# Causal linear attention followed by a top-8 mixture of experts

A Trainium2 kernel in Tile, and a series of changes to it. Each change is traced through the code, then its result is given.

The kernel first walks 2048 tokens in four blocks of 512: each block is normalised, transposed into `xT` and projected per group into keys and queries with a rotary embedding and a positive feature map. `attend` handles chunks of 128 tokens in two halves of 64, with TensorE computing scores, state increments and outputs in PSUM, VectorE masking and scaling, and a running `state` per group; the denominators take a trip through the DRAM tiles `recip`. `output`, `route` and `list_further` add the residual, pick eight of 64 experts per token and list tokens per expert in DRAM slots. A second phase gathers the listed rows, runs the 32 real experts with streamed weights, and scatters the results into `acc` and `out`. Pools with fixed slot counts hold all on-chip data; a slot is reused only after every accessor of its earlier tile is done, and generated semaphores order the engines and DMAs.

## The inputs

The reference program's inputs, by name, type and shape:

~~~text
L0_attn_x: float32 [1, 2048, 512]
L0_attn_Wq: float32 [2048, 512]
L0_attn_Wk: float32 [512, 512]
L0_attn_Wv: float32 [512, 512]
L0_attn_Wo: float32 [512, 2048]
L0_ffn_w_cls: float32 [64, 512]
L0_ffn_bias: float32 [64]
L0_ffn_w_gate_up: float32 [32, 512, 512]
L0_ffn_w_down: float32 [32, 256, 512]
~~~

## The kernel

This version passes the check below.

~~~python
from contextlib import ExitStack
import concourse.bass as bass
import concourse.tile as tile
from concourse import mybir
from concourse.bass import ts
from concourse.masks import make_identity
from concourse._compat import with_exitstack
F32 = mybir.dt.float32
I32 = mybir.dt.int32
BF16 = mybir.dt.bfloat16
AF = mybir.ActivationFunctionType
ALU = mybir.AluOpType
AX = mybir.AxisListType
PSUM = bass.MemoryType.PSUM
DRAM = bass.MemoryType.DRAM
P = 128
S = 2048
D = 512
H = 16
G = 4
R = H // G
T = 64
HD = 128
SB = 512
NSB = S // SB
NC = SB // P
KD = D // P
E = 32
EZ = 64
TOPK = 8
CAP = 256
Q = 4
NQ = E // Q
SL = P // Q
C2 = SL + P
NCOL = NQ + 2 * E
FI = 256
NU = 10
AHEAD_W = 5
SCALE = 1.5
BIG = 16384.0
NONE = 4096
LISTED = S // P - 2
NS = P * NCOL
XW = D + E
XR = S + P
@with_exitstack
def linattn_moe(
    ctx: ExitStack,
    tc: tile.TileContext,
    x: bass.AP,
    wqT: bass.AP,
    wkT: bass.AP,
    wvT: bass.AP,
    woT: bass.AP,
    wcT: bass.AP,
    bias: bass.AP,
    wgu: bass.AP,
    wdn: bass.AP,
    cosT: bass.AP,
    sinT: bass.AP,
    out: bass.AP,
):
    nc = tc.nc
    dram = ctx.enter_context(tc.tile_pool(name="dram", bufs=1, space=DRAM))
    const = ctx.enter_context(tc.tile_pool(name="const", bufs=1))
    rows = dram.tile([XR, XW], F32, name="rows")
    acc = dram.tile([XR, D], F32, name="acc")
    slots = [dram.tile([NS, 1], I32, name=f"slots{k}") for k in range(TOPK)]
    recip = [[dram.tile([R, SL, P], F32, name=f"recip_{sb}_{g}") for g in range(G)] for sb in range(NSB)]
    ident = const.tile([P, P], F32, name="ident")
    make_identity(nc, ident)
    causal = const.tile([P, T], F32, name="causal")
    before = const.tile([P, P], F32, name="before")
    nc.gpsimd.memset(before, 1.0)
    nc.gpsimd.affine_select(
        out=before, in_=before, compare_op=ALU.is_gt, fill=0.0, base=0,
        pattern=[[1, P]], channel_multiplier=-1,
    )
    ones = const.tile([P, P], F32, name="ones")
    nc.gpsimd.memset(ones, 1.0)
    pick = const.tile([P, NC, SL], F32, name="pick")
    nc.gpsimd.memset(pick, 0.0)
    for c in range(NC):
        nc.gpsimd.memset(pick[:, c, c : c + 1], 1.0)
    zend = const.tile([P, G], F32, name="zend")
    mhalf = const.tile([P, NC], F32, name="mhalf")
    nc.gpsimd.memset(mhalf, -0.5)
    off_e = const.tile([P, E], F32, name="off_e")
    nc.gpsimd.iota(off_e, pattern=[[-1, NQ], [-SL * NCOL, Q]], base=int(BIG), channel_multiplier=0,
                   allow_small_or_imprecise_dtypes=True)
    off_2 = const.tile([P, E], F32, name="off_2")
    nc.gpsimd.iota(off_2, pattern=[[1 - 2 * Q, NQ], [SL * NCOL - 2, Q]], base=SL * NCOL - NQ,
                   channel_multiplier=0, allow_small_or_imprecise_dtypes=True)
    places = const.tile([P, SL], F32, name="places")
    nc.gpsimd.iota(places, pattern=[[1, SL]], base=0, channel_multiplier=0,
                   allow_small_or_imprecise_dtypes=True)
    tok2 = const.tile([P, S // P, 2], BF16, name="tok2")
    nc.gpsimd.iota(tok2[:, :, 0], pattern=[[0, S // P]], base=0, channel_multiplier=1,
                   allow_small_or_imprecise_dtypes=True)
    nc.gpsimd.iota(tok2[:, :, 1], pattern=[[1, S // P]], base=-NONE // P, channel_multiplier=0,
                   allow_small_or_imprecise_dtypes=True)
    held = const.tile([P, NQ, 2], F32, name="held")
    nc.gpsimd.memset(held, 0.0)
    nobody_f = const.tile([P, NQ], F32, name="nobody_f")
    nc.gpsimd.iota(nobody_f, pattern=[[0, NQ]], base=S, channel_multiplier=1,
                   allow_small_or_imprecise_dtypes=True)
    bits = const.tile([P, E // 2], F32, name="bits")
    nc.gpsimd.memset(bits[:, 0:1], 1.0)
    for i in (1, 2, 4, 8):
        nc.gpsimd.tensor_scalar(bits[:, i : 2 * i], bits[:, :i], float(2 ** i), None, ALU.mult)
    mine = const.tile([P, Q], F32, name="mine")
    nc.gpsimd.memset(mine, 0.0)
    for j in range(Q):
        nc.gpsimd.memset(mine[ts(j, SL), j : j + 1], 1.0)
    tok = const.tile([P, S // P], I32, name="tok")
    nc.gpsimd.iota(tok, pattern=[[P, S // P]], base=0, channel_multiplier=1)
    nobody = const.tile([P, NCOL], I32, name="nobody")
    nc.gpsimd.iota(nobody, pattern=[[0, NCOL]], base=S, channel_multiplier=1)
    selcum = const.tile([P, E], F32, name="selcum")
    nc.gpsimd.memset(selcum, 0.0)
    bias_r = const.tile([P, EZ], F32, name="bias_r")
    wc = const.tile([P, KD, EZ], F32, name="wc")
    idx = const.tile([P, 2 * E], I32, name="idx")
    idx_8b = const.tile([P, TOPK, NQ], I32, name="idx_8b")
    idx_m_f = const.tile([P, NQ], F32, name="idx_m_f")
    ai_last = const.tile([P, TOPK], I32, name="ai_last")
    flags = const.tile([P, 4], I32, name="flags")
    slots_v = [t.rearrange("(p j) o -> p (j o)", p=P) for t in slots]
    units = ctx.enter_context(tc.tile_pool(name="units", bufs=NU))
    weights = {}
    more_units = []
    def load_pair(i):
        home = units if i % 5 < 3 else more_units[0]
        tag = "unit" if home is units else "more"
        for e in (2 * i, 2 * i + 1):
            gu = home.tile([P, KD, 2, FI // P, P], F32, tag=tag, name=f"gu_{e}")
            nc.sync.dma_start(out=gu.rearrange("p k a c f -> p k (a c f)"),
                              in_=wgu[e].rearrange("(k p) f -> p k f", p=P))
            weights[e] = gu
        dn = home.tile([P, 2, FI // P, D], F32, tag=tag, name=f"dn_{i}")
        for j in range(2):
            nc.sync.dma_start(out=dn[:, j], in_=wdn[2 * i + j].rearrange("(k p) f -> p k f", p=P))
            weights[2 * i + j] = weights[2 * i + j], dn[:, j]
    def list_further(ch, ai):
        for k in range(TOPK):
            nc.gpsimd.indirect_dma_start(
                out=slots[k][:, :],
                out_offset=bass.IndirectOffsetOnAxis(ap=ai[:, k : k + 1], axis=0),
                in_=tok[:, ch : ch + 1],
                in_offset=None,
                bounds_check=NS - 1,
                oob_is_err=False,
            )
    with ExitStack() as ph:
        wts = ph.enter_context(tc.tile_pool(name="wts", bufs=1))
        blk = ph.enter_context(tc.tile_pool(name="blk", bufs=2))
        xnp = ph.enter_context(tc.tile_pool(name="xnp", bufs=1))
        qkp = ph.enter_context(tc.tile_pool(name="qkp", bufs=2))
        zp = ph.enter_context(tc.tile_pool(name="zp", bufs=1))
        rdp = ph.enter_context(tc.tile_pool(name="rdp", bufs=NC - 1))
        rowp = ph.enter_context(tc.tile_pool(name="rowp", bufs=NC))
        vap = ph.enter_context(tc.tile_pool(name="vap", bufs=NC))
        otp = ph.enter_context(tc.tile_pool(name="otp", bufs=G))
        stp = ph.enter_context(tc.tile_pool(name="stp", bufs=2))
        tmp = ph.enter_context(tc.tile_pool(name="tmp", bufs=2))
        sml = ph.enter_context(tc.tile_pool(name="sml", bufs=2))
        p_tr = ph.enter_context(tc.tile_pool(name="p_tr", bufs=1, space=PSUM))
        p_pj = ph.enter_context(tc.tile_pool(name="p_pj", bufs=2, space=PSUM))
        p_sc = ph.enter_context(tc.tile_pool(name="p_sc", bufs=2, space=PSUM))
        p_o = ph.enter_context(tc.tile_pool(name="p_o", bufs=1, space=PSUM))
        p_ms = ph.enter_context(tc.tile_pool(name="p_ms", bufs=1, space=PSUM))
        def load_row(ch, use):
            t = rowp.tile([P, D], F32, tag="row", name=f"x{use}_{ch}")
            nc.sync.dma_start(out=t, in_=x[ts(ch, P), :])
            return t
        def load_block(sb):
            xs = [load_row(sb * NC + c, "n") for c in range(NC)]
            if sb == 0:
                first_weights()
            cs = blk.tile([P, SB], F32, tag="cs", name=f"cs_{sb}")
            nc.sync.dma_start(out=cs, in_=cosT[:, ts(sb, SB)])
            sn = blk.tile([P, SB], F32, tag="sn", name=f"sn_{sb}")
            nc.sync.dma_start(out=sn, in_=sinT[:, ts(sb, SB)])
            return xs, cs, sn
        wk = units.tile([P, KD, G * HD], F32, tag="unit", name="wk")
        wv = units.tile([P, KD, G * HD], F32, tag="unit", name="wv")
        wq = [units.tile([P, KD, R * HD], F32, tag="unit", name=f"wq_{g}") for g in range(G)]
        wo = [units.tile([P, R, D], F32, tag="unit", name=f"wo_{g}") for g in range(G)]
        def first_weights():
            nc.sync.dma_start(out=wk, in_=wkT.rearrange("(k p) o -> p k o", p=P))
            nc.sync.dma_start(out=wq[0], in_=wqT[:, ts(0, R * HD)].rearrange("(k p) o -> p k o", p=P))
        upto = tmp.tile([P, P], F32, tag="qz", name="upto")
        nc.gpsimd.memset(upto, 1.0)
        nc.gpsimd.affine_select(
            out=upto, in_=upto, compare_op=ALU.is_ge, fill=0.0, base=0,
            pattern=[[1, P]], channel_multiplier=-1,
        )
        for a in range(P // T):
            nc.gpsimd.tensor_copy(causal[ts(a, T)], upto[ts(a, T), ts(a, T)])
        blocks = {0: load_block(0)}
        nc.sync.dma_start(out=wv, in_=wvT.rearrange("(k p) o -> p k o", p=P))
        for g in range(1, G):
            nc.sync.dma_start(out=wq[g], in_=wqT[:, ts(g, R * HD)].rearrange("(k p) o -> p k o", p=P))
        for g in range(G):
            nc.sync.dma_start(out=wo[g], in_=woT[ts(g, R * HD), :].rearrange("(h p) o -> p h o", p=P))
        nc.sync.dma_start(out=wc, in_=wcT.rearrange("(k p) o -> p k o", p=P))
        nc.sync.dma_start(out=bias_r, in_=bias.to_broadcast([P, EZ]))
        def rstd_of(var, n, name):
            v = sml.tile([P, n], F32, tag=f"lnv{n}", name=f"lnv_{name}")
            nc.vector.tensor_scalar(v, var, 1e-5, None, ALU.add)
            r = sml.tile([P, n], F32, tag=f"lnr{n}", name=f"lnr_{name}")
            rstd_of.last = nc.gpsimd.tensor_tensor(r, v, mhalf[:, :n], ALU.pow)
            return r
        def norm_block(sb):
            xs, _, _ = blocks[sb]
            mv = sml.tile([P, NC, 2], F32, tag="mv4", name=f"mv_{sb}")
            for c in range(NC):
                st = sml.tile([P, 6], F32, tag="st", name=f"st_{sb}_{c}")
                nc.vector.bn_stats(st, xs[c])
                nc.vector.bn_aggr(mv[:, c, :], st)
            rstd = rstd_of(mv[:, :, 1], NC, f"{sb}")
            xT = xnp.tile([P, KD, SB], F32, tag="xT", name=f"xT_{sb}")
            for c in range(NC):
                xn = xs[c]
                nc.vector.tensor_scalar(
                    xn, xn, mv[:, c, 0:1], rstd[:, c : c + 1], ALU.subtract, ALU.mult
                )
                pt = p_tr.tile([P, KD, P], F32, tag="tr", name=f"pxt_{sb}_{c}")
                for k in range(KD):
                    nc.tensor.transpose(pt[:, k, :], xn[:, ts(k, P)], ident)
                nc.scalar.copy(xT[:, :, ts(c, P)], pt)
            return xT
        def values(sb, c, xT):
            pv = p_pj.tile([P, G, HD], F32, tag="pj", name=f"pv_{sb}_{c}")
            pvf = pv.rearrange("p g d -> p (g d)")
            for k in range(KD):
                nc.tensor.matmul(pvf, lhsT=xT[:, k, ts(c, P)], rhs=wv[:, k, :],
                                 start=(k == 0), stop=(k == KD - 1))
            va = vap.tile([P, G, HD], F32, tag="va", name=f"va_{sb}_{c}")
            nc.scalar.copy(va, pv)
            return va
        def rope_feature(dst, ps, sb, name):
            _, cs, sn = blocks[sb]
            b = tmp.tile([P, SB], F32, tag="rb", name=f"rb_{name}")
            hh = HD // 2
            nc.vector.tensor_tensor(dst, ps, cs, ALU.mult)
            nc.vector.tensor_tensor(b[:hh], ps[hh:], sn[hh:], ALU.mult)
            nc.vector.tensor_tensor(b[hh:], ps[:hh], sn[:hh], ALU.mult)
            nc.vector.tensor_tensor(dst, dst, b, ALU.add)
            nc.vector.tensor_scalar(b, dst, 0.0, None, ALU.min)
            nc.scalar.activation(b, b, AF.Exp)
            nc.vector.scalar_tensor_tensor(dst, dst, 0.0, b, ALU.max, ALU.add)
        def project(sb, g, xT):
            kT = qkp.tile([P, SB], F32, tag="kT", name=f"kT_{sb}_{g}")
            pk = p_pj.tile([P, SB], F32, tag="pj", name=f"pk_{sb}_{g}")
            for k in range(KD):
                nc.tensor.matmul(pk, lhsT=wk[:, k, ts(g, HD)], rhs=xT[:, k, :],
                                 start=(k == 0), stop=(k == KD - 1))
            rope_feature(kT, pk, sb, f"k{sb}_{g}")
            zT = zp.tile([P, SB], F32, tag="zT", name=f"zT_{sb}_{g}")
            nc.vector.tensor_tensor_scan(zT, ones[:, 0:1].to_broadcast([P, SB]), kT,
                                         zend[:, g : g + 1] if sb else 0.0, ALU.mult, ALU.add)
            if sb < NSB - 1:
                nc.scalar.copy(zend[:, g : g + 1], zT[:, SB - 1 :])
            qT = qkp.tile([P, R, SB], F32, tag="qT", name=f"qT_{sb}_{g}")
            for r in range(R):
                pq = p_pj.tile([P, SB], F32, tag="pj", name=f"pq_{sb}_{g}_{r}")
                for k in range(KD):
                    nc.tensor.matmul(pq, lhsT=wq[g][:, k, ts(r, HD)], rhs=xT[:, k, :],
                                     start=(k == 0), stop=(k == KD - 1))
                rope_feature(qT[:, r, :], pq, sb, f"q{sb}_{g}_{r}")
            pd = p_ms.tile([P, P], F32, tag="ms", name=f"pd_{sb}_{g}")
            for c in range(NC):
                cc = ts(c, P)
                qz = tmp.tile([P, R, P], F32, tag="qz", name=f"qz_{sb}_{g}_{c}")
                nc.vector.tensor_tensor(qz, qT[:, :, cc], zT[:, cc].unsqueeze(1).to_broadcast([P, R, P]),
                                        ALU.mult)
                for r in range(R):
                    nc.tensor.matmul(pd[ts(r, SL)], lhsT=pick[:, c, :], rhs=qz[:, r, :],
                                     start=(c == 0), stop=(c == NC - 1))
            rd = sml.tile([P, P], F32, tag="rd", name=f"rd_{sb}_{g}", bufs=1)
            nc.vector.tensor_scalar(rd, pd, 1e-6, None, ALU.add)
            nc.vector.reciprocal(rd, rd)
            nc.sync.dma_start(out=recip[sb][g].rearrange("r m t -> (r m) t"), in_=rd)
            rds = []
            for c in range(NC):
                t = rdp.tile([P, R, P], F32, tag="rds", name=f"rds_{sb}_{g}_{c}")
                nc.sync.dma_start(out=t, in_=recip[sb][g][:, c, :].unsqueeze(0).to_broadcast([P, R, P]))
                rds.append(t)
            pk = p_tr.tile([P, NC, HD], F32, tag="tr", name=f"pk_{sb}_{g}")
            for c in range(NC):
                nc.tensor.transpose(pk[:, c, :], kT[:, ts(c, P)], ident)
            kk = tmp.tile([P, NC, HD], F32, tag="kk", name=f"kk_{sb}_{g}", bufs=1)
            nc.scalar.copy(kk, pk)
            return kT, qT, rds, kk
        state = [None] * G
        def attend(sb, g, c, proj, va, oT):
            kT, qT, rds, kk = proj
            n = f"{sb}_{g}_{c}"
            cc = ts(c, P)
            halves = range(P // T)
            half = [slice(c * P + a * T, c * P + (a + 1) * T) for a in halves]
            old = state[g]
            psk = p_sc.tile([P, R * T + 2 * HD], F32, tag="sc", name=f"psk_{n}")
            psc = psk[:, : R * T].rearrange("p (r t) -> p r t", r=R)
            pst = psk[:, R * T :].rearrange("p (a d) -> p a d", a=2)
            for a in halves:
                nc.tensor.matmul(psc[ts(a, T)], lhsT=kT[:, half[a]], rhs=qT[:, :, half[a]],
                                 start=True, stop=True)
            n_new = 2 if sb < NSB - 1 or c < NC - 1 else 1
            for a in range(n_new):
                to = slice(0, (a + 1) * T)
                nc.tensor.matmul(pst[:, a], lhsT=kk[to, c], rhs=va[to, g, :], start=True, stop=True)
            new = stp.tile([P, 2, HD], F32, tag=f"st{g}", name=f"state_{n}")
            if old is None:
                nc.vector.tensor_copy(new, pst)
            else:
                nc.vector.tensor_tensor(new[:, :n_new], pst[:, :n_new],
                                        old[:, 1:].to_broadcast([P, n_new, HD]), ALU.add)
            state[g] = new
            at = tmp.tile([P, R, T], F32, tag="at", name=f"at_{n}")
            nc.vector.tensor_tensor(at, psc, causal.unsqueeze(1).to_broadcast([P, R, T]), ALU.mult)
            pos = []
            for a in halves:
                po = p_o.tile([P, R, T], F32, tag=f"o{a}", name=f"po_{n}_{a}")
                before_half = (old[:, 1] if old is not None else None, new[:, 0])[a]
                if before_half is not None:
                    nc.tensor.matmul(po, lhsT=before_half, rhs=qT[:, :, half[a]], start=True, stop=False)
                pos.append((po, before_half is None))
            for a, (po, first) in enumerate(pos):
                nc.tensor.matmul(po, lhsT=va[ts(a, T), g, :], rhs=at[ts(a, T)], start=first, stop=True)
            for a, (po, first) in enumerate(pos):
                nc.vector.tensor_tensor(oT[:, :, half[a]], po, rds[c][:, :, ts(a, T)], ALU.mult)
        def output(sb, c, oTs, between=None):
            ch = sb * NC + c
            x1 = load_row(ch, "1")
            px = p_pj.tile([P, D], F32, tag="pj", name=f"px_{ch}")
            for h in range(H):
                if between is not None and h == H // 2:
                    between()
                nc.tensor.matmul(px, lhsT=oTs[h // R][:, h % R, ts(c, P)], rhs=wo[h // R][:, h % R, :],
                                 start=(h == 0), stop=(h == H - 1))
            nc.vector.tensor_tensor(x1, px, x1, ALU.add)
            nc.scalar.dma_start(out=acc[ts(ch, P), :], in_=x1)
            st = sml.tile([P, 6], F32, tag="st", name=f"st2_{ch}")
            nc.vector.bn_stats(st, x1)
            mv = sml.tile([P, 2], F32, tag="mv", name=f"mv2_{ch}")
            nc.vector.bn_aggr(mv, st)
            rstd = rstd_of(mv[:, 1:2], 1, f"2_{ch}")
            xw = tmp.tile([P, XW], F32, tag="xw", name=f"xw_{ch}")
            nc.vector.tensor_scalar(xw[:, :D], x1, mv[:, 0:1], rstd, ALU.subtract, ALU.mult)
            return xw
        def route(ch, xw):
            pt = p_tr.tile([P, KD, P], F32, tag="tr", name=f"prt_{ch}")
            for k in range(KD):
                nc.tensor.transpose(pt[:, k, :], xw[:, ts(k, P)], ident)
            xrT = tmp.tile([P, KD, P], F32, tag="qz", name=f"xrT_{ch}")
            nc.scalar.copy(xrT, pt)
            pl = p_ms.tile([P, EZ], F32, tag="ms", name=f"pl_{ch}")
            for k in range(KD):
                nc.tensor.matmul(pl, lhsT=xrT[:, k, :], rhs=wc[:, k, :],
                                 start=(k == 0), stop=(k == KD - 1))
            nmx = sml.tile([P, 1], F32, tag="nmx", name=f"nmx_{ch}")
            nc.vector.tensor_reduce(nmx, pl, AX.X, ALU.max, negate=True)
            sc = sml.tile([P, EZ], F32, tag="scr", name=f"scr_{ch}")
            nc.scalar.activation(sc, pl, AF.Exp, bias=nmx)
            sm = sml.tile([P, 1], F32, tag="sm", name=f"sm_{ch}")
            nc.vector.tensor_reduce(sm, sc, AX.X, ALU.add)
            nc.vector.reciprocal(sm, sm)
            nc.vector.tensor_scalar(sc, sc, sm, None, ALU.mult)
            sb_ = sml.tile([P, EZ], F32, tag="sbias", name=f"sbias_{ch}")
            nc.vector.tensor_tensor(sb_, sc, bias_r, ALU.add)
            t8 = sml.tile([P, TOPK], F32, tag="t8", name=f"t8_{ch}")
            nc.vector.max(out=t8, in_=sb_)
            rest = sml.tile([P, EZ], F32, tag="rest", name=f"rest_{ch}")
            nc.vector.match_replace(out=rest, in_to_replace=t8, in_values=sb_, imm_value=-3.0e38)
            sel = sml.tile([P, EZ], F32, tag="sel", name=f"sel_{ch}")
            nc.vector.tensor_tensor(sel, sb_, rest, ALU.not_equal)
            nc.vector.tensor_tensor(sc, sc, sel, ALU.mult)
            ws = sml.tile([P, 1], F32, tag="ws", name=f"ws_{ch}")
            nc.vector.tensor_reduce(ws, sc, AX.X, ALU.add)
            nc.vector.tensor_scalar(ws, ws, 1e-20, None, ALU.add)
            nc.vector.reciprocal(ws, ws)
            nc.vector.tensor_scalar(sc, sc, ws, SCALE, ALU.mult, ALU.mult)
            wz = sml.tile([P, 1], F32, tag="wz", name=f"wz_{ch}")
            nc.vector.tensor_reduce(wz, sc[:, E:], AX.X, ALU.add)
            nc.vector.tensor_scalar(wz, wz, 1.0, None, ALU.add)
            nc.vector.tensor_scalar(xw[:, D:], sc[:, :E], wz, None, ALU.mult)
            nc.scalar.dma_start(out=rows[ts(ch, P), :], in_=xw)
            pp = p_ms.tile([P, E], F32, tag="ms", name=f"pp_{ch}")
            nc.tensor.matmul(pp, lhsT=before, rhs=sel[:, :E], start=True, stop=False)
            nc.tensor.matmul(pp, lhsT=ones, rhs=selcum, start=False, stop=True)
            nc.vector.tensor_tensor(selcum, selcum, sel[:, :E], ALU.add)
            pos = sml.tile([P, E], F32, tag="pos", name=f"pos_{ch}")
            nc.vector.tensor_copy(pos, pp)
            if ch >= LISTED:
                free = sml.tile([P, E], F32, tag="hi", name=f"free_{ch}")
                nc.vector.tensor_scalar(free, sel[:, :E], -float(NONE), float(NONE), ALU.mult, ALU.add)
                nc.vector.tensor_tensor(free, pos, free, ALU.add)
                here = tmp.tile([P, E, SL], BF16, tag="rb", name=f"here_{ch}")
                ph_ = p_ms.tile([P, NQ, 2], F32, tag="ms", name=f"ph_{ch}")
                for i in range(2):
                    es = slice(i * E // 2, (i + 1) * E // 2)
                    nc.vector.tensor_tensor(here[:, es],
                                            free[:, es].unsqueeze(2).to_broadcast([P, E // 2, SL]),
                                            places.unsqueeze(1).to_broadcast([P, E // 2, SL]), ALU.is_equal)
                    for q in range(i * NQ // 2, (i + 1) * NQ // 2):
                        nc.tensor.matmul(ph_[:, q, :],
                                         lhsT=here[:, Q * q : Q * (q + 1), :].rearrange("p e s -> p (e s)"),
                                         rhs=tok2[:, ch, :], start=True, stop=True)
                nc.vector.tensor_tensor(held, held, ph_, ALU.add)
            hi = sml.tile([P, E], F32, tag="hi", name=f"hi_{ch}")
            nc.vector.tensor_scalar(hi, pos, float(C2), float(P * NCOL - 1), ALU.is_ge, ALU.mult)
            mi = sml.tile([P, E], F32, tag="mi", name=f"mi_{ch}")
            nc.vector.scalar_tensor_tensor(mi, pos, float(SL), off_2, ALU.is_ge, ALU.mult)
            ad = sml.tile([P, E], F32, tag="ad", name=f"ad_{ch}")
            nc.vector.scalar_tensor_tensor(ad, pos, -float(NCOL), off_e, ALU.mult, ALU.add)
            nc.vector.tensor_tensor(hi, hi, mi, ALU.add)
            nc.vector.tensor_tensor(ad, ad, hi, ALU.add)
            ok = sml.tile([P, E], F32, tag="ok", name=f"ok_{ch}")
            nc.vector.scalar_tensor_tensor(ok, pos, float(CAP), sel[:, :E], ALU.is_lt, ALU.mult)
            nc.vector.tensor_tensor(ad, ad, ok, ALU.mult)
            a8 = sml.tile([P, TOPK], F32, tag="a8", name=f"a8_{ch}")
            nc.vector.max(out=a8, in_=ad)
            ai = ai_last
            if ch < S // P - 1:
                ai = sml.tile([P, TOPK], I32, tag="ai", name=f"ai_{ch}")
            nc.vector.tensor_scalar(ai, a8, -1.0, BIG, ALU.mult, ALU.add)
            return ch, ai
        def route_and_list(ch, xw):
            list_further(*route(ch, xw))
        xTs = {0: norm_block(0)}
        for t in slots_v:
            nc.gpsimd.dma_start(out=t, in_=nobody)
        zeros = tmp.tile([P, XW], F32, tag="xw", name="zeros")
        nc.gpsimd.memset(zeros, 0.0)
        nc.gpsimd.dma_start(out=rows[S:XR, :], in_=zeros)
        nc.gpsimd.dma_start(out=acc[S:XR, :], in_=zeros[:, :D])
        projs = {(0, 0): project(0, 0, xTs[0])}
        oTs = {}
        waiting = []
        for sb in range(NSB):
            last = sb == NSB - 1
            if not last:
                blocks[sb + 1] = load_block(sb + 1)
            for g in range(G):
                if g == 0:
                    vas = [values(sb, c, xTs[sb]) for c in range(NC)]
                if g + 1 < G:
                    projs[sb, g + 1] = project(sb, g + 1, xTs[sb])
                elif not last:
                    xTs[sb + 1] = norm_block(sb + 1)
                    projs[sb + 1, 0] = project(sb + 1, 0, xTs[sb + 1])
                if last and g == G - 1:
                    for i in range(2):
                        load_pair(i)
                oT = otp.tile([P, R, SB], F32, tag="oT", name=f"oT_{sb}_{g}")
                oTs[sb, g] = oT
                for c in range(NC):
                    attend(sb, g, c, projs[sb, g], vas[c], oT)
                    if g == G - 1:
                        if c != 1 and waiting:
                            route_and_list(*waiting.pop(0))
                        if c >= 1:
                            waiting.append((sb * NC + c - 1,
                                            output(sb, c - 1, [oTs[sb, i] for i in range(G)])))
            listed = []
            if last:
                for k in range(TOPK):
                    nc.sync.dma_start(out=idx_8b[:, k, :], in_=slots_v[k][:, :NQ])
                idx_m = sml.tile([P, NQ], I32, tag="idx_m", name="idx_m", bufs=1)
                nc.vector.tensor_reduce(idx_m, idx_8b.rearrange("p k c -> p c k"), AX.X, ALU.min)
                nc.vector.tensor_copy(idx_m_f, idx_m)
            xw = output(sb, NC - 1, [oTs[sb, i] for i in range(G)],
                        (lambda: listed.append(route(*waiting.pop(0)))) if last else None)
            with tc.issue_after(rstd_of.last.ins):
                for one in listed:
                    list_further(*one)
            while waiting:
                route_and_list(*waiting.pop(0))
            if last:
                route(sb * NC + NC - 1, xw)
            else:
                waiting.append((sb * NC + NC - 1, xw))
        pc = p_ms.tile([P, E], F32, tag="ms", name="pc")
        nc.tensor.matmul(pc, lhsT=ones, rhs=selcum, start=True, stop=True)
        big = sml.tile([P, 2, 2, E // 2], F32, tag="big", name="big")
        for i, n in enumerate((SL, C2)):
            nc.vector.tensor_scalar(big[:, i].rearrange("p a b -> p (a b)"), pc, float(n) + 0.5, None,
                                    ALU.is_ge)
        bigf = big.rearrange("p i a b -> p (i a) b")
        nc.vector.tensor_tensor(bigf, bigf, bits.unsqueeze(1).to_broadcast([P, 4, E // 2]), ALU.mult)
        bsum = sml.tile([P, 4], F32, tag="bsum", name="bsum")
        nc.vector.tensor_reduce(bsum, bigf, AX.X, ALU.add)
        nc.vector.tensor_copy(flags, bsum)
    more_units.append(ctx.enter_context(tc.tile_pool(name="more", bufs=6)))
    xgp = ctx.enter_context(tc.tile_pool(name="xgp", bufs=1))
    xep = ctx.enter_context(tc.tile_pool(name="xep", bufs=2))
    yp = ctx.enter_context(tc.tile_pool(name="yp", bufs=4))
    q_tr = ctx.enter_context(tc.tile_pool(name="q_tr", bufs=2, space=PSUM))
    q_gu = ctx.enter_context(tc.tile_pool(name="q_gu", bufs=2, space=PSUM))
    q_ta = ctx.enter_context(tc.tile_pool(name="q_ta", bufs=2, space=PSUM))
    q_y = ctx.enter_context(tc.tile_pool(name="q_y", bufs=2, space=PSUM))
    NF = FI // P
    M2 = CAP - C2
    EARLY = 3
    FIRST = 2
    AHEAD = Q
    idx8 = xgp.tile([P, TOPK, 2 * E], I32, name="idx8")
    idx_f = xgp.tile([P, NQ], F32, name="idx_f")
    idx_b = xgp.tile([P, NQ], I32, name="idx_b")
    idx_s = xgp.tile([P, NQ], I32, name="idx_s")
    same = xgp.tile([P, NQ, P], F32, name="same")
    _, words = nc.values_load_multi_w_load_instructions(
        flags[0:1, :], min_val=0, max_val=65535,
        skip_runtime_bounds_check_because="a sum of 16 different powers of two below 2^16",
    )
    def more(i, e):
        return (words[2 * i + e // 16] >> (e % 16)) & 1
    xg_b = [xgp.tile([P, XW], F32, name=f"xg_b{i}") for i in range(NQ)]
    xg_o = [xgp.tile([P, XW], F32, name=f"xg_o{i}") for i in range(AHEAD + 1)]
    xg_t = [xgp.tile([P, XW], F32, name=f"xg_t{i}") for i in range(AHEAD + 1)]
    for t in xg_o + xg_t:
        nc.scalar.mul(t, ident[:, 0:1].to_broadcast([P, XW]), 0.0)
    nc.vector.scalar_tensor_tensor(idx_f, held[:, :, 1], float(P), held[:, :, 0], ALU.mult, ALU.add)
    nc.vector.scalar_tensor_tensor(idx_f, idx_f, float(NONE), idx_m_f, ALU.add, ALU.min)
    nc.vector.tensor_copy(idx_b, idx_f)
    def find_same():
        dup = xep.tile([P, NQ], F32, tag="dup", name="dup")
        for i in range(NQ // Q):
            pr = q_tr.tile([P, Q, P], F32, tag="tr", name=f"pr_{i}")
            for j in range(Q):
                q = i * Q + j
                nc.tensor.matmul(pr[:, j, :], lhsT=idx_f[:, q : q + 1].to_broadcast([P, P]), rhs=ident,
                                 start=True, stop=True)
            qs = slice(i * Q, (i + 1) * Q)
            nc.vector.tensor_tensor(same[:, qs, :], pr, idx_f[:, qs].unsqueeze(2).to_broadcast([P, Q, P]),
                                    ALU.is_equal)
            later = yp.tile([P, Q, P], F32, tag="z", name=f"later_{i}", bufs=2)
            nc.vector.tensor_tensor(later, same[:, qs, :], before.unsqueeze(1).to_broadcast([P, Q, P]),
                                    ALU.mult)
            nc.vector.tensor_reduce(dup[:, qs], later, AX.X, ALU.max)
        row = xep.tile([P, NQ], F32, tag="row", name="row")
        nc.vector.tensor_tensor(row, nobody_f, idx_f, ALU.subtract)
        nc.vector.tensor_tensor(row, row, dup, ALU.mult)
        nc.vector.tensor_tensor(row, row, idx_f, ALU.add)
        nc.vector.tensor_copy(idx_s, row)
    def column(e, i):
        return idx[:, 2 * e + i : 2 * e + i + 1]
    def gather(t, i, n):
        return nc.gpsimd.indirect_dma_start(
            out=t,
            out_offset=None,
            in_=rows[:, :],
            in_offset=bass.IndirectOffsetOnAxis(ap=i, axis=0),
            bounds_check=n - 1,
            oob_is_err=False,
        )
    def gather_over(e):
        with tc.If(more(0, e)):
            gather(xg_o[e % (AHEAD + 1)], column(e, 0), S)
            gather(xg_t[e % (AHEAD + 1)], column(e, 1), S)
    def scatter(y, i):
        nc.gpsimd.indirect_dma_start(
            out=acc[:, :],
            out_offset=bass.IndirectOffsetOnAxis(ap=i, axis=0),
            in_=y,
            in_offset=None,
            bounds_check=XR - 1,
            compute_op=ALU.add,
        )
    def transposed(n, xg, xeT, m):
        pt = q_tr.tile([P, KD, P], F32, tag="tr", name=f"pe_{n}")
        for k in range(KD):
            nc.tensor.transpose(pt[:, k, :], xg[:, ts(k, P)], ident)
        nc.vector.tensor_copy(xeT, pt[:, :, :m])
    def group_up(q):
        xg = xg_b[q]
        xeT = xep.tile([P, KD, P], F32, tag="xeT_b", name=f"xeT_b{q}")
        transposed(f"b{q}", xg, xeT, P)
        wg = xep.tile([P, Q], F32, tag="wg", name=f"wg_{q}")
        nc.vector.tensor_tensor(wg, xg[:, D + Q * q : D + Q * (q + 1)], mine, ALU.mult)
        w = xep.tile([P, 1], F32, tag="w", name=f"w_{q}")
        nc.vector.tensor_reduce(w, wg, AX.X, ALU.add)
        acts = []
        for c in range(NF):
            pu = q_gu.tile([P, 2, P], F32, tag="gu", name=f"pu_b{q}_{c}")
            for k in range(KD):
                for j in range(Q):
                    nc.tensor.matmul(pu[ts(j, SL)], lhsT=xeT[:, k, ts(j, SL)],
                                     rhs=weights[Q * q + j][0][:, k, :, c, :],
                                     start=(k == 0), stop=(k == KD - 1))
            act = xep.tile([P, P], F32, tag=f"act_b{c}", name=f"act_b{q}_{c}")
            nc.scalar.activation(act, pu[:, 0, :], AF.Silu)
            nc.vector.scalar_tensor_tensor(act, act, w, pu[:, 1, :], ALU.mult, ALU.mult)
            acts.append(act)
        return acts
    def group_down(q, acts):
        py = q_y.tile([P, D], F32, tag="y", name=f"py_b{q}")
        for c, act in enumerate(acts):
            pa = q_ta.tile([P, P], F32, tag="ta", name=f"pa_{q}_{c}")
            nc.tensor.transpose(pa, act, ident)
            aT = xep.tile([P, P], F32, tag="aT_b", name=f"aT_b{q}_{c}")
            nc.scalar.copy(aT, pa)
            for j in range(Q):
                nc.tensor.matmul(py[ts(j, SL), :], lhsT=aT[:, ts(j, SL)], rhs=weights[Q * q + j][1][:, c, :],
                                 start=(c == 0), stop=(c == NF - 1))
        y = yp.tile([P, D], F32, tag="y", name=f"y_b{q}")
        nc.vector.tensor_copy(y, py)
        ps = q_y.tile([P, D], F32, tag="y", name=f"ps_{q}")
        nc.tensor.matmul(ps, lhsT=same[:, q, :], rhs=y, start=True, stop=True)
        z = yp.tile([P, D], F32, tag="z", name=f"z_{q}", bufs=2)
        if q < NQ - 1:
            nc.scalar.copy(z, ps)
            scatter(z, idx_s[:, q : q + 1])
        else:
            nc.vector.tensor_tensor(z, ps, so_far, ALU.add)
            last = nc.gpsimd.indirect_dma_start(
                out=out,
                out_offset=bass.IndirectOffsetOnAxis(ap=idx_s[:, q : q + 1], axis=0),
                in_=z,
                in_offset=None,
                bounds_check=S - 1,
                oob_is_err=False,
            )
            tc.add_manual_dep(last.ins, copied.ins.name,
                              mybir.DependencyInfo(mybir.DependencyClass.Sync, mybir.DependencyReason.DATA),
                              reason="rows of the output are written after the copy")
    def over(e, parts):
        n = f"{e}_{len(parts)}"
        m = sum(k for _, k in parts)
        xeT = xep.tile([P, KD, P + M2], F32, tag="xeT", name=f"xeT_{n}")
        at = 0
        for i, (xg, k) in enumerate(parts):
            transposed(f"{n}_{i}", xg, xeT[:, :, at : at + k], k)
            at += k
        aTs = []
        for c in range(NF):
            pu = q_gu.tile([P, 2, P + M2], F32, tag="gu", name=f"pu_{n}_{c}")
            for a in range(2):
                for k in range(KD):
                    nc.tensor.matmul(pu[:, a, :m], lhsT=weights[e][0][:, k, a, c, :], rhs=xeT[:, k, :m],
                                     start=(k == 0), stop=(k == KD - 1))
            aT = xep.tile([P, P + M2], F32, tag=f"aT{c}", name=f"aT_{n}_{c}")
            nc.scalar.activation(aT[:, :m], pu[:, 0, :m], AF.Silu)
            nc.vector.tensor_tensor(aT[:, :m], aT[:, :m], pu[:, 1, :m], ALU.mult)
            aTs.append(aT)
        at = 0
        pys = []
        for i, (xg, k) in enumerate(parts):
            pys.append(q_y.tile([P, D], F32, tag="y", name=f"py_{n}_{i}"))
        for c in range(NF):
            at = 0
            for py, (xg, k) in zip(pys, parts):
                nc.tensor.matmul(py[:k, :], lhsT=aTs[c][:, at : at + k], rhs=weights[e][1][:, c, :],
                                 start=(c == 0), stop=(c == NF - 1))
                at += k
        for i, (py, (xg, k)) in enumerate(zip(pys, parts)):
            y = yp.tile([P, D], F32, tag="y", name=f"y_{n}_{i}")
            if i:
                nc.vector.tensor_scalar(y[:k], py[:k], xg[:k, D + e : D + e + 1], None, ALU.mult)
            else:
                nc.scalar.mul(y[:k], py[:k], xg[:k, D + e : D + e + 1])
            scatter(y[:k], column(e, i)[:k])
    for i in range(2, AHEAD_W):
        load_pair(i)
    for q in range(EARLY):
        g = gather(xg_b[q], idx_b[:, q : q + 1], XR)
    with tc.issue_after(g.ins):
        list_further(S // P - 1, ai_last)
        for q in range(EARLY, NQ):
            gather(xg_b[q], idx_b[:, q : q + 1], XR)
    ahead = group_up(0)
    find_same()
    for q in range(FIRST):
        group_down(q, ahead)
        ahead = group_up(q + 1) if q + 1 < FIRST else None
    for k in range(TOPK):
        nc.scalar.dma_start(out=idx8[:, k, :], in_=slots_v[k][:, NQ:])
    nc.vector.tensor_reduce(idx, idx8.rearrange("p k c -> p c k"), AX.X, ALU.min)
    for e in range(AHEAD):
        gather_over(e)
    for q in range(NQ):
        if q < NQ - 1:
            for e in range(Q * q, E if q == NQ - 2 else Q * (q + 1)):
                if e + AHEAD < E:
                    gather_over(e + AHEAD)
                one = xg_o[e % (AHEAD + 1)], P
                two = xg_t[e % (AHEAD + 1)], M2
                with tc.If(more(0, e)):
                    with tc.If(more(1, e)) as cond:
                        over(e, [one, two])
                    with cond.Else():
                        over(e, [one])
        else:
            so_far = xg_o[0][:, :D]
            nc.gpsimd.indirect_dma_start(
                out=so_far,
                out_offset=None,
                in_=acc[:, :],
                in_offset=bass.IndirectOffsetOnAxis(ap=idx_b[:, q : q + 1], axis=0),
                bounds_check=XR - 1,
                oob_is_err=False,
            )
            copied = nc.sync.dma_start(out=out, in_=acc[:S, :])
        if ahead:
            group_down(q, ahead)
        for i in range(2 * q, 2 * q + 2):
            if i + AHEAD_W < E // 2:
                load_pair(i + AHEAD_W)
        if FIRST <= q + 1 < NQ:
            ahead = group_up(q + 1)
def _rope_tables():
    import numpy as np
    inv = np.float32(1.0) / np.power(
        np.float32(10000.0), np.arange(0, HD, 2, dtype=np.float32) / np.float32(HD)
    )
    freqs = np.outer(inv.astype(np.float32), np.arange(S, dtype=np.float32))
    cos, sin = np.cos(freqs), np.sin(freqs)
    return (
        np.ascontiguousarray(np.concatenate([cos, cos], 0), dtype=np.float32),
        np.ascontiguousarray(np.concatenate([sin, -sin], 0), dtype=np.float32),
    )
def kernel(**inputs):
    import numpy as np
    import concourse.bacc as bacc
    from concourse.bass_utils import run_bass_kernel_spmd
    given = {name: np.asarray(a) for name, a in inputs.items()}
    cosT, sinT = _rope_tables()
    arrays = {
        "x": given["L0_attn_x"].reshape(S, D),
        "wqT": given["L0_attn_Wq"].T,
        "wkT": given["L0_attn_Wk"].T,
        "wvT": given["L0_attn_Wv"].T,
        "woT": given["L0_attn_Wo"].T,
        "wcT": given["L0_ffn_w_cls"].T,
        "bias": given["L0_ffn_bias"].reshape(1, EZ),
        "wgu": given["L0_ffn_w_gate_up"],
        "wdn": given["L0_ffn_w_down"],
        "cosT": cosT,
        "sinT": sinT,
    }
    arrays = {f"in_{name}_dram": np.ascontiguousarray(a) for name, a in arrays.items()}
    nc = bacc.Bacc("TRN2", target_bir_lowering=False, num_devices=1)
    args = [
        nc.dram_tensor(name, a.shape, mybir.dt.from_np(a.dtype), kind="ExternalInput").ap()
        for name, a in arrays.items()
    ]
    args.append(nc.dram_tensor("out_0_dram", (S, D), F32, kind="ExternalOutput").ap())
    with tile.TileContext(nc) as tc:
        linattn_moe(tc, *args)
    r = run_bass_kernel_spmd(nc, [arrays], core_ids=[0])
    return r.results[0]["out_0_dram"].reshape(1, S, D)
~~~

## The check

Each version is built for the chip and then run in the instruction-level simulator with its race detector on. The run must end, and the outputs must be finite and agree with the reference within bounds. A version can fail by a data race (a PSUM bank conflict among them), a semaphore race, a deadlock, NaN or inf, wrong values, a read of memory that it has not written, or a refusal by the build. The simulator fills memory that was never written with NaN and refuses most reads of bytes that still belong to an earlier tile. Tile gives a tile its slot at its first write; tiles of one tag take their slots in the order in which the code first writes them, while other ready work may be reordered; a deadlock over slots is found when the kernel is built.

## Change 1, to the kernel above

~~~diff
--- before.py
+++ after.py
@@ -251,6 +251,13 @@
             nc.vector.tensor_scalar(b, dst, 0.0, None, ALU.min)
             nc.scalar.activation(b, b, AF.Exp)
             nc.vector.scalar_tensor_tensor(dst, dst, 0.0, b, ALU.max, ALU.add)
+        def by_token(sb, g, kT):
+            pk = p_tr.tile([P, NC, HD], F32, tag="tr", name=f"pk_{sb}_{g}")
+            for c in range(NC):
+                nc.tensor.transpose(pk[:, c, :], kT[:, ts(c, P)], ident)
+            kk = tmp.tile([P, NC, HD], F32, tag="kk", name=f"kk_{sb}_{g}", bufs=1)
+            nc.scalar.copy(kk, pk)
+            return kk
         def project(sb, g, xT):
             kT = qkp.tile([P, SB], F32, tag="kT", name=f"kT_{sb}_{g}")
             pk = p_pj.tile([P, SB], F32, tag="pj", name=f"pk_{sb}_{g}")
@@ -288,15 +295,10 @@
                 t = rdp.tile([P, R, P], F32, tag="rds", name=f"rds_{sb}_{g}_{c}")
                 nc.sync.dma_start(out=t, in_=recip[sb][g][:, c, :].unsqueeze(0).to_broadcast([P, R, P]))
                 rds.append(t)
-            pk = p_tr.tile([P, NC, HD], F32, tag="tr", name=f"pk_{sb}_{g}")
-            for c in range(NC):
-                nc.tensor.transpose(pk[:, c, :], kT[:, ts(c, P)], ident)
-            kk = tmp.tile([P, NC, HD], F32, tag="kk", name=f"kk_{sb}_{g}", bufs=1)
-            nc.scalar.copy(kk, pk)
-            return kT, qT, rds, kk
+            return kT, qT, rds
         state = [None] * G
-        def attend(sb, g, c, proj, va, oT):
-            kT, qT, rds, kk = proj
+        def attend(sb, g, c, proj, kk, va, oT):
+            kT, qT, rds = proj
             n = f"{sb}_{g}_{c}"
             cc = ts(c, P)
             halves = range(P // T)
@@ -457,8 +459,9 @@
                         load_pair(i)
                 oT = otp.tile([P, R, SB], F32, tag="oT", name=f"oT_{sb}_{g}")
                 oTs[sb, g] = oT
+                kk = by_token(sb, g, projs[sb, g][0])
                 for c in range(NC):
-                    attend(sb, g, c, projs[sb, g], vas[c], oT)
+                    attend(sb, g, c, projs[sb, g], kk, vas[c], oT)
                     if g == G - 1:
                         if c != 1 and waiting:
                             route_and_list(*waiting.pop(0))
~~~

The change moves the transposes of `kT` and the copy into `kk` from `project` into a new function `by_token`, which the main loop calls just before a group's `attend` calls. Two things are to be checked: whether `kT` still holds its group's keys in `qkp` when `by_token` reads it, and whether the single slots of `tr` and `kk` are released in an order that lets every later first write proceed.

`qkp` is opened with `bufs=2`. In iteration `g` the loop calls `project` for the following group, if there is one, then `by_token(sb, g, projs[sb, g][0])`, then the four `attend` calls. At `by_token` the two `kT` slots therefore hold group `g` and, where there is one, the following group. The next `kT` comes from the `project` of the next iteration and takes the slot of group `g`, which is released only after all its accessors, the transposes and `attend` among them. `by_token` reads its own group's keys.

The single `tr` slot serves `pxt_`, `pk_` and `prt_`, and one `nc.scalar.copy` frees each. The copy of `pk` needs the one `kk` slot, which the `pst` matmuls of the previous group's four `attend` calls free. Those stand earlier and use no later `tr` tile. The copy of `pxt_` waits for readers of the previous `xT`, which are `values` and `project` calls already written. The copy of `prt_` needs a `qz` slot, freed by earlier matmuls into `pd` or `pl`. Every wait behind these two slots leads to earlier code, so no circle forms.

Verdict: it passes the check.

Result: the version passed the check.

## Change 2, to the kernel above

~~~diff
--- before.py
+++ after.py
@@ -279,7 +279,7 @@
                 for r in range(R):
                     nc.tensor.matmul(pd[ts(r, SL)], lhsT=pick[:, c, :], rhs=qz[:, r, :],
                                      start=(c == 0), stop=(c == NC - 1))
-            rd = sml.tile([P, P], F32, tag="rd", name=f"rd_{sb}_{g}", bufs=1)
+            rd = sml.tile([P, P], F32, tag="rd", name=f"rd_{sb}_{g}")
             nc.vector.tensor_scalar(rd, pd, 1e-6, None, ALU.add)
             nc.vector.reciprocal(rd, rd)
             nc.sync.dma_start(out=recip[sb][g].rearrange("r m t -> (r m) t"), in_=rd)
~~~

The change drops `bufs=1` from the tile `rd` in `project`, so that tag takes the two slots that `sml` gives by default. Two things are to be checked: whether the pools open together with `sml` still fit in a partition of SBUF with the second `rd` slot, and whether each `rd` slot is rewritten only after its DMA into `recip` has read it.

Per partition, the pools opened before `sml` take, in KiB: `const` 5.25, `units` 80, `blk` 8, `xnp` 8, `qkp` 20, `zp` 2, `rdp` 6, `rowp` 8, `vap` 8, `otp` 32, `stp` 8 and `tmp` 16.25, together 201.5. In `sml` the other two-slot tags sum to 2400 bytes when each is padded to 32, `rd` is 512 bytes, and `idx_m` keeps one slot of 32. The pool now needs 2 x (2400 + 512) + 32 = 5856 bytes, or 5.72 KiB. The total is 207.22 KiB, and the Trainium skill (SBUF — State Buffer) gives about 208 KiB usable, so the pools fit.

Each `rd` tile has three accessors: the `tensor_scalar`, the `reciprocal` and the `nc.sync.dma_start` into `recip[sb][g]`. With two slots, the `tensor_scalar` of one `project` takes the slot from two calls earlier. The release of that tile depends on all three accessors, the completed DMA included. `recip` holds a separate DRAM tile for every `sb` and `g`, so the values stored there are not overwritten either.

Verdict: it passes the check.

Result: the version passed the check.

## Change 3, to the kernel above

~~~diff
--- before.py
+++ after.py
@@ -158,7 +158,7 @@
         xnp = ph.enter_context(tc.tile_pool(name="xnp", bufs=1))
         qkp = ph.enter_context(tc.tile_pool(name="qkp", bufs=2))
         zp = ph.enter_context(tc.tile_pool(name="zp", bufs=1))
-        rdp = ph.enter_context(tc.tile_pool(name="rdp", bufs=NC - 1))
+        rdp = ph.enter_context(tc.tile_pool(name="rdp", bufs=NC))
         rowp = ph.enter_context(tc.tile_pool(name="rowp", bufs=NC))
         vap = ph.enter_context(tc.tile_pool(name="vap", bufs=NC))
         otp = ph.enter_context(tc.tile_pool(name="otp", bufs=G))
~~~

The change raises the `rdp` pool from `NC - 1` slots to `NC`, so all four `rds` tiles of a group can be held at once. Two things are to be checked: whether each `rds` slot is refilled for a later group only after the `attend` that reads it, and whether the pools open together with `rdp` still fit in a partition of SBUF.

The last readers of an `rds` tile are the multiplies `nc.vector.tensor_tensor(oT[:, :, half[a]], po, rds[c][:, :, ts(a, T)], ALU.mult)` for both halves. With four slots, the tile for chunk `c` of the next group takes the slot of chunk `c` of this one. Its broadcast DMA is the first write and waits for the release that follows those multiplies. The refill order holds.

One `rds` tile is [P, R, P] in F32, 4 x 128 x 4 = 2 KiB per partition, so `rdp` grows from 6 to 8 KiB. In KiB, `const` takes 5.25, `units` 80, `blk` 8, `xnp` 8, `qkp` 20, `zp` 2, `rowp` 8, `vap` 8, `otp` 32, `stp` 8 and `tmp` 16.25. With `rdp` that is 203.5.

The Trainium skill (SBUF — State Buffer) gives about 208 KiB usable, which leaves about 4.5. `sml`, opened next, needs two slots of 2400 bytes plus 512 for `rd` and 32 for `idx_m`: 5344 bytes, or 5.22 KiB. It does not fit, and the build cannot place that pool.

Verdict: the build refuses it.

Result: the version was refused by the build.

~~~text
ValueError: Not enough space for pool "sml" with 5.21875 kb per partition, max_allocated=0 in MemoryType.SB. There was 4.34375 kb per partition left
  Pool allocated at kernel.py:167
  line 752, in kernel: linattn_moe(tc, *args)
~~~

## Change 4, to the kernel above

~~~diff
--- before.py
+++ after.py
@@ -158,7 +158,7 @@
         xnp = ph.enter_context(tc.tile_pool(name="xnp", bufs=1))
         qkp = ph.enter_context(tc.tile_pool(name="qkp", bufs=2))
         zp = ph.enter_context(tc.tile_pool(name="zp", bufs=1))
-        rdp = ph.enter_context(tc.tile_pool(name="rdp", bufs=NC - 1))
+        rdp = ph.enter_context(tc.tile_pool(name="rdp", bufs=NC))
         rowp = ph.enter_context(tc.tile_pool(name="rowp", bufs=NC))
         vap = ph.enter_context(tc.tile_pool(name="vap", bufs=NC))
         otp = ph.enter_context(tc.tile_pool(name="otp", bufs=G))
@@ -166,9 +166,10 @@
         tmp = ph.enter_context(tc.tile_pool(name="tmp", bufs=2))
         sml = ph.enter_context(tc.tile_pool(name="sml", bufs=2))
         p_tr = ph.enter_context(tc.tile_pool(name="p_tr", bufs=1, space=PSUM))
+        p_st = ph.enter_context(tc.tile_pool(name="p_st", bufs=1, space=PSUM))
         p_pj = ph.enter_context(tc.tile_pool(name="p_pj", bufs=2, space=PSUM))
-        p_sc = ph.enter_context(tc.tile_pool(name="p_sc", bufs=2, space=PSUM))
-        p_o = ph.enter_context(tc.tile_pool(name="p_o", bufs=1, space=PSUM))
+        p_sc = ph.enter_context(tc.tile_pool(name="p_sc", bufs=1, space=PSUM))
+        p_o = ph.enter_context(tc.tile_pool(name="p_o", bufs=2, space=PSUM))
         p_ms = ph.enter_context(tc.tile_pool(name="p_ms", bufs=1, space=PSUM))
         def load_row(ch, use):
             t = rowp.tile([P, D], F32, tag="row", name=f"x{use}_{ch}")
@@ -190,7 +191,7 @@
         def first_weights():
             nc.sync.dma_start(out=wk, in_=wkT.rearrange("(k p) o -> p k o", p=P))
             nc.sync.dma_start(out=wq[0], in_=wqT[:, ts(0, R * HD)].rearrange("(k p) o -> p k o", p=P))
-        upto = tmp.tile([P, P], F32, tag="qz", name="upto")
+        upto = tmp.tile([P, P], F32, tag="kk", name="upto")
         nc.gpsimd.memset(upto, 1.0)
         nc.gpsimd.affine_select(
             out=upto, in_=upto, compare_op=ALU.is_ge, fill=0.0, base=0,
@@ -288,30 +289,33 @@
                 t = rdp.tile([P, R, P], F32, tag="rds", name=f"rds_{sb}_{g}_{c}")
                 nc.sync.dma_start(out=t, in_=recip[sb][g][:, c, :].unsqueeze(0).to_broadcast([P, R, P]))
                 rds.append(t)
-            pk = p_tr.tile([P, NC, HD], F32, tag="tr", name=f"pk_{sb}_{g}")
-            for c in range(NC):
-                nc.tensor.transpose(pk[:, c, :], kT[:, ts(c, P)], ident)
-            kk = tmp.tile([P, NC, HD], F32, tag="kk", name=f"kk_{sb}_{g}", bufs=1)
-            nc.scalar.copy(kk, pk)
-            return kT, qT, rds, kk
+            return kT, qT, rds
         state = [None] * G
         def attend(sb, g, c, proj, va, oT):
-            kT, qT, rds, kk = proj
+            kT, qT, rds = proj
             n = f"{sb}_{g}_{c}"
             cc = ts(c, P)
             halves = range(P // T)
             half = [slice(c * P + a * T, c * P + (a + 1) * T) for a in halves]
-            old = state[g]
-            psk = p_sc.tile([P, R * T + 2 * HD], F32, tag="sc", name=f"psk_{n}")
+            psk = p_sc.tile([P, (R * T + HD)], F32, tag="sc", name=f"psk_{n}")
             psc = psk[:, : R * T].rearrange("p (r t) -> p r t", r=R)
-            pst = psk[:, R * T :].rearrange("p (a d) -> p a d", a=2)
             for a in halves:
                 nc.tensor.matmul(psc[ts(a, T)], lhsT=kT[:, half[a]], rhs=qT[:, :, half[a]],
                                  start=True, stop=True)
+            nc.tensor.transpose(psk[:, R * T :], kT[:, cc], ident)
+            at = tmp.tile([P, R, T], F32, tag="at", name=f"at_{n}")
+            nc.vector.tensor_tensor(at, psc, causal.unsqueeze(1).to_broadcast([P, R, T]), ALU.mult)
+            kk = tmp.tile([P, HD], F32, tag="kk", name=f"kk_{n}")
+            nc.scalar.copy(kk, psk[:, R * T :])
+            po = p_o.tile([P, P // T, R, T], F32, tag="o", name=f"po_{n}")
+            old = state[g]
+            if old is not None:
+                nc.tensor.matmul(po[:, 0], lhsT=old[:, 1], rhs=qT[:, :, half[0]], start=True, stop=False)
             n_new = 2 if sb < NSB - 1 or c < NC - 1 else 1
+            pst = p_st.tile([P, 2, HD], F32, tag="pst", name=f"pst_{n}")
             for a in range(n_new):
                 to = slice(0, (a + 1) * T)
-                nc.tensor.matmul(pst[:, a], lhsT=kk[to, c], rhs=va[to, g, :], start=True, stop=True)
+                nc.tensor.matmul(pst[:, a], lhsT=kk[to], rhs=va[to, g, :], start=True, stop=True)
             new = stp.tile([P, 2, HD], F32, tag=f"st{g}", name=f"state_{n}")
             if old is None:
                 nc.vector.tensor_copy(new, pst)
@@ -319,19 +323,12 @@
                 nc.vector.tensor_tensor(new[:, :n_new], pst[:, :n_new],
                                         old[:, 1:].to_broadcast([P, n_new, HD]), ALU.add)
             state[g] = new
-            at = tmp.tile([P, R, T], F32, tag="at", name=f"at_{n}")
-            nc.vector.tensor_tensor(at, psc, causal.unsqueeze(1).to_broadcast([P, R, T]), ALU.mult)
-            pos = []
+            nc.tensor.matmul(po[:, 1], lhsT=new[:, 0], rhs=qT[:, :, half[1]], start=(old is None), stop=False)
             for a in halves:
-                po = p_o.tile([P, R, T], F32, tag=f"o{a}", name=f"po_{n}_{a}")
-                before_half = (old[:, 1] if old is not None else None, new[:, 0])[a]
-                if before_half is not None:
-                    nc.tensor.matmul(po, lhsT=before_half, rhs=qT[:, :, half[a]], start=True, stop=False)
-                pos.append((po, before_half is None))
-            for a, (po, first) in enumerate(pos):
-                nc.tensor.matmul(po, lhsT=va[ts(a, T), g, :], rhs=at[ts(a, T)], start=first, stop=True)
-            for a, (po, first) in enumerate(pos):
-                nc.vector.tensor_tensor(oT[:, :, half[a]], po, rds[c][:, :, ts(a, T)], ALU.mult)
+                nc.tensor.matmul(po[:, a], lhsT=va[ts(a, T), g, :], rhs=at[ts(a, T)],
+                                 start=False, stop=(a == 1))
+            nc.vector.tensor_tensor(oT[:, :, cc].rearrange("p r (a t) -> p a r t", a=P // T), po,
+                                    rds[c].rearrange("p r (a t) -> p a r t", a=P // T), ALU.mult)
         def output(sb, c, oTs, between=None):
             ch = sb * NC + c
             x1 = load_row(ch, "1")
~~~

The change transposes keys per chunk inside `attend`, moves `pst` to its own pool, joins both output halves in one `po` tile, and resizes `rdp`, `p_sc`, `p_o` and `kk`. Two things are to be checked: whether the `start` flags make each half of `po` begin afresh and keep its partial sum, and whether the resized pools fit in SBUF and in the eight PSUM banks.

`po` is [P, 2, 4, 64] in F32, 2 KiB, one whole bank, and `start=True` clears the written bits of that bank. Without `old`, only the `po[:, 1]` state matmul starts, so half 0 overwrites on clear bits and half 1 adds. With `old`, `po[:, 0]` starts, `po[:, 1]` overwrites, and both `va` matmuls add. The flags hold. `rdp` at 8 KiB and `tmp` at 15.25 bring the SBUF total to 207.72 of about 208 KiB. PSUM takes 1 + 1 + 2 + 1 + 2 + 1 = 8 banks.

The final loop decides: `nc.tensor.matmul(po[:, a], lhsT=va[ts(a, T), g, :], rhs=at[ts(a, T)],`. The operands lie on partitions 0-63, then 64-127, so the two matmuls use different row tiles of the PE array. Both write 128 partitions of one bank, columns 0-255 and 256-511, with no wait between them.

The Trainium skill (PSUM — Partial Sum Buffer) says that different row tiles may not write one bank quadrant at the same time, and that software must order them. Disjoint columns do not separate them. The first `attend` already races.

Verdict: it fails with a data race.

Result: the version failed with a data race.

~~~text
PsumBankConflict: PSUM bank conflict (core 0): PE WRITE(po_0_0_0_561) and the earlier PE WRITE(po_0_0_0_561) both use PSUM bank 5, partitions 0-31, and nothing orders them: the earlier instruction is PE instruction #104 and engine PE is only synchronized with PE instructions through #101. PSUM collision: two Tensor Engine matmuls from different row tiles (stationary operands at SBUF partitions 0 and 64, tiling mode 64x128) write the same PSUM bank quadrant (partitions 0-127 and 0-127) without ordering. The PE array runs different row tiles of one tiling mode concurrently; on trn2 this is NRT error 1004 (PSUM_COLLISION) at 4 or more fp32 columns per matmul and silently wrong sums at 1-2 columns. Order the two with a semaphore wait, or put them on different banks. (neuron-cc's scheduler fences such pairs, in a pass concourse does not run; Tile serializes the accesses to each PSUM bank.)
[cut]
~~~
